# A change to a kernel

A Trainium2 kernel in raw Bass. Each change is traced through the code before it is run; then its result is given, and at the end why.

## The inputs

The reference program's inputs, by name, type and shape:

~~~text
x: float32 [4, 512, 512]
ctx_512: float32 [4, 512, 128]
L0_xattn_W_k: float32 [128, 128]
L0_xattn_b_k: float32 [128]
L0_xattn_ln_gamma: float32 [512]
L0_xattn_ln_beta: float32 [512]
L0_ffn_w_gate: float32 [2048, 512]
L0_ffn_w_up: float32 [2048, 512]
L0_ffn_w_down: float32 [512, 2048]
L1_ffn_gate_w: float32 [512, 8]
L1_ffn_w0: float32 [8, 512, 1024]
L1_ffn_w1: float32 [8, 512, 1024]
L1_ffn_wo: float32 [8, 1024, 512]
L1_ffn_decoder_segment_ids: int32 [4, 512]
L1_ffn_decoder_positions: int32 [4, 512]
~~~

## The kernel

This version passes the check below. Parts that the changes do not touch are left out, as marked.

~~~python
import math
from contextlib import ExitStack
import concourse.bass as bass
import numpy as np
from concourse import mybir
F32 = mybir.dt.float32
F32R = mybir.dt.float32r
BF16 = mybir.dt.bfloat16
I32 = mybir.dt.int32
ALU = mybir.AluOpType
ACT = mybir.ActivationFunctionType
AX = mybir.AxisListType
P = 128
BATCH, SEQ, D = 4, 512, 512
TILES = BATCH * SEQ // P
ST = SEQ // P
DC = D // P
CTX = 128
FF = 2048
FC = FF // P
HEADS, KVH, HD = 32, 8, 16
GROUP = HEADS // KVH
EXPERTS, MOE = 8, 1024
MTILES = 2 * TILES + EXPERTS - 1
ROWS = MTILES * P
EPS_SCORE, EPS_LN, EPS_Q = 1e-6, 1e-5, 1e-5
SCORE_SCALE = D ** -0.5
MAGIC = 1.5 * 2.0 ** 23
HAD_D, HAD_FF = 1.0 / math.sqrt(D), 1.0 / math.sqrt(FF)
class Count:
    def __init__(self, eng, sem, carrier=None):
        self.eng, self.sem, self.n, self.loops, self.carrier = eng, sem, 0, [], carrier
    def enter(self, i, per):
        self.loops.append((i, per, self.n))
    def leave(self, times):
        _, per, before = self.loops.pop()
        assert self.n - before == per, (self.n - before, per)
        self.n = before + per * times
    def inc(self, instruction):
        instruction.then_inc(self.sem, 1)
        self.n += 1
    def wait(self):
        value = self.n
        for i, per, _ in self.loops:
            value = value + i * per
        self.eng.wait_ge(self.sem, value)
        if self.carrier is not None:
            self.eng.sem_inc(self.carrier, 1)
    def step(self, instruction):
        self.inc(instruction)
        self.wait()
class Map:
    def __init__(self, nc, start, end):
        self.nc, self.start, self.at, self.end = nc, start, start, end
    def again(self):
        self.at = self.start
    def tile(self, name, shape, dtype=F32):
        size = int(np.prod(shape[1:])) * mybir.dt.size(dtype)
        t = self.nc.alloc_sbuf_tensor_at(name, list(shape), dtype, offset=self.at)
        self.at += (size + 31) // 32 * 32
        assert self.at <= self.end, (name, self.at - self.end)
        return t
def network(nc, x, ctx_512, w_k, b_k, ln_gamma, ln_beta, w_gate, w_up, w_down, gate_w, w0, w1, wo,
            c_ident, c_hadamard, c_before, c_routing, out):
    with ExitStack() as stack:
        def sem(name):
            return stack.enter_context(nc.semaphore(name))
        first = (nc.sbuf_base + 63) // 64 * 64
        keep = Map(nc, first, first + 37 * 1024)
        X = keep.tile("x_tiles", [P, TILES * D])
        ident = keep.tile("ident", [P, P])
        ident_b = keep.tile("ident_bf16", [P, P], BF16)
        st6 = keep.tile("ln_stats6", [P, ST * 6])
        mv = keep.tile("ln_mean_var", [P, ST * 2])
        var_eps = keep.tile("ln_var_eps", [P, ST])
        rstd = keep.tile("ln_rstd", [P, ST])
        half_neg = keep.tile("minus_half", [P, ST])
        magic = keep.tile("magic", [P, 1])
        ones = keep.tile("ones", [P, P])
        silu_first = keep.tile("silu_first", [P, 1])
        abs_sum = keep.tile("weight_abs_sum", [P, 3])
        w_mean = keep.tile("weight_scale", [P, 3])
        w_thr = keep.tile("weight_threshold", [P, 3])
        w_nthr = keep.tile("weight_neg_threshold", [P, 3])
        st6_all = keep.tile("stats6_all", [P, TILES * 6])
        mv_all = keep.tile("mean_var_all", [P, TILES * 2])
        ve_all = keep.tile("var_eps_all", [P, TILES])
        rstd_all = keep.tile("rstd_all", [P, TILES])
        half_neg_all = keep.tile("minus_half_all", [P, TILES])
# ... lines 90 to 92 left out
        raw = [big.tile(f"raw_weight{i}", [P, FF * D // P]) for i in range(2)]
        wgu_t = [big.tile(f"{n}_ternary_t", [P, DC * FF], BF16) for n in ("gate", "up")]
        wd_t = big.tile("down_ternary_t", [P, FC * D], BF16)
        big.again()
        Y = big.tile("inner_t", [P, FC * SEQ])
        Z = big.tile("inner_half_rotated_t", [P, FC * SEQ])
        big.again()
        Y_lo = big.tile("inner_rotated_t_second", [P, FC * SEQ], F32R)
        Z_hi = big.tile("inner_rotated_t_first", [P, FC * SEQ], F32R)
        big.again()
        h_lo = big.tile("normed_tiles_t_second", [P, ST * D], F32R)
        neg = [small.tile(f"below_threshold{i}", [P, 512], BF16) for i in range(2)]
        tern = [small.tile(f"ternary_rows{i}", [P, 512], BF16) for i in range(2)]
        small.start = small.at
        a_p = small.tile("normed_tokens", [P, ST * D])
        a_pt = small.tile("normed_t", [P, DC * SEQ])
        ctx_t = small.tile("context_t", [CTX, BATCH * SEQ])
        kv_t = small.tile("kv_t", [CTX, SEQ])
        kv = small.tile("kv_tokens", [P, ST * CTX])
        o_t = small.tile("pair_product_t", [CTX, SEQ])
        gamma = small.tile("gamma_rows", [P, SEQ])
        beta = small.tile("beta_rows", [P, SEQ])
        wk_sb = small.tile("w_k", [CTX, CTX])
        wk_t = small.tile("w_k_t", [CTX, CTX])
        bk_col = small.tile("b_k_column", [CTX, 1])
        a_e = small.tile("score_exp", [P, ST * SEQ])
        a_mx = small.tile("score_neg_max", [P, ST])
        a_sum = small.tile("score_exp_sum", [P, ST])
        a_rs = small.tile("score_exp_rsum", [P, ST])
        keep_small = small.at
        a_z = small.tile("score_normed", [P, ST * SEQ])
        small.at = keep_small
        ctx_raw = small.tile("context_tokens", [P, TILES * CTX])
        small.again()
        h_b = small.tile("normed_or_scaled_tokens", [P, ST * D])
        here = small.at
        h_hi = small.tile("normed_tiles_t_first", [P, ST * D], F32R)
        small.at = here
        z_s = [small.tile("inner_rotated_rows0", [P, FF])]
        had = small.tile("hadamard", [P, DC * D], F32R)
        diag = small.tile("token_scale_diagonals", [P, ST * P])
        scale_rows = small.tile("token_scale_rows", [P, SEQ])
        q_b = small.tile("quantised_tokens", [P, FF], BF16)
        q_t = small.tile("quantised_t", [P, DC * SEQ], BF16)
        g_s = [small.tile(f"gate_scaled{i}", [P, SEQ]) for i in range(2)]
        g_silu = [small.tile(f"gate_silu{i}", [P, SEQ]) for i in range(2)]
        z_s.append(Map(nc, small.at - 4 * 4 * SEQ, small.at).tile("inner_rotated_rows1", [P, FF]))
        h_n = small.tile("normed_tokens_of_batch", [P, ST * D])
        q2_t = Map(nc, first_small, first_small + 4096).tile("inner_quantised_t", [P, FC * P], BF16)
        am = small.tile("abs_max", [P, ST])
        am_c = small.tile("abs_max_clipped", [P, ST])
        am_r = small.tile("abs_max_reciprocal", [P, ST])
        fac = small.tile("quantise_factor", [P, ST])
        tok_scale = small.tile("token_scale", [P, ST])
        inner_scale = small.tile("inner_scale", [P, ST])
        am2 = small.tile("inner_abs_max", [P, ST])
        am2_c = small.tile("inner_abs_max_clipped", [P, ST])
        am2_r = small.tile("inner_abs_max_reciprocal", [P, ST])
        fac2 = small.tile("inner_quantise_factor", [P, ST])
        deq = small.tile("inner_dequantise", [P, ST])
# ... lines 153 to 155 left out
        ctx_c = dims_at.tile("context_tokens_again", [P, TILES * CTX])
        dims = [dims_at.tile(f"dims_of_tokens{i}", [P, SEQ]) for i in range(2)]
        dims_hi = [dims_at.tile(f"dims_first{i}", [P, SEQ], F32R) for i in range(2)]
        dims_lo = [dims_at.tile(f"dims_second{i}", [P, SEQ], F32R) for i in range(2)]
        qn = dims_at.tile("query_normed", [P, ST * D])
        v_u = [(keep if i < 4 else small).tile(f"value_and_one{i}", [P, ST * 32]) for i in range(8)]
        prob = [small.tile(f"probabilities{i}", [P, GROUP * SEQ]) for i in range(2)]
        q_r = [small.tile(f"query_rows{i}", [P, 2 * SEQ], F32R) for i in range(4)]
        k_r = [small.tile(f"key_rows{i}", [P, SEQ], F32R) for i in range(4)]
        att_t = [small.tile(f"attended_t{i}", [P, SEQ]) for i in range(2)]
        nm = [small.tile(f"neg_max{i}", [P, ST * GROUP]) for i in range(2)]
        nm_parts = small.tile("neg_max_parts", [P, P], F32R)
        nm_t = [small.tile(f"neg_max_rows{i}", [32, P], F32R) for i in range(2)]
        att_r = small.tile("attended_rsum", [P, ST * GROUP])
        att_n = [small.tile(f"attended_normed{i}", [P, ST * GROUP * HD]) for i in range(2)]
        zero_rows = small.tile("zero_rows", [P, D])
        BLOCK = DC * MOE
        w_r = Map(nc, first, small.end).tile("expert_weight_parts", [P, (small.start - first) // 4 + 2 * BLOCK], F32R)
        W_IN = [[(big.start - first) // 4, (big.start - first) // 4 + 2 * BLOCK],
                [0, (small.start - first) // 4]]
        WO_RAW = W_IN[0][1] + 2 * BLOCK
        WO = WO_RAW + BLOCK
        def block(name, column):
            at = first + 4 * column
            return Map(nc, at, at + 4 * BLOCK).tile(name, [P, BLOCK])
# ... lines 181 to 183 left out
        X2 = big.tile("x_tiles_again", [P, TILES * D])
        small.again()
        xn = small.tile("normed_all", [P, TILES * D])
        here = small.at
        x_in = [small.tile(f"sorted_tokens{i}", [P, D]) for i in range(2)]
        x_hi = small.tile("sorted_tokens_t_first", [P, D], F32R)
        x_lo = small.tile("sorted_tokens_t_second", [P, D], F32R)
        h_d = small.tile("expert_inner", [P, MOE])
        h_hi_d = small.tile("expert_inner_t_first", [P, MOE], F32R)
        h_lo_d = small.tile("expert_inner_t_second", [P, MOE], F32R)
        y_out = [small.tile(f"expert_out{i}", [P, D]) for i in range(2)]
        routed, small = small, Map(nc, here, small.at)
        xn_t = [small.tile(f"normed_all_t{i}", [P, D]) for i in range(4)]
        past_end = small.tile("past_end", [1, MTILES * EXPERTS])
        mt = {n: small.tile(f"tile_{n}", [1, MTILES]) for n in ("expert", "half", "parity")}
        mt_i = {n: small.tile(f"tilei_{n}", [1, MTILES], I32) for n in ("expert", "half")}
        gw = small.tile("router_weights", [P, DC * EXPERTS])
        before = small.tile("strictly_before", [P, P])
        num_e = small.tile("expert_numbers", [P, TILES * EXPERTS])
        num_tile = small.tile("tile_numbers", [1, MTILES * EXPERTS])
        lg = small.tile("logits", [P, TILES * EXPERTS])
        top = small.tile("logits_sorted", [P, TILES * EXPERTS])
        chosen = [small.tile(f"chosen{k}", [P, TILES * EXPERTS]) for k in range(2)]
        both = small.tile("chosen_either", [P, TILES * EXPERTS])
        running = small.tile("running_counts", [P, (TILES + 1) * EXPERTS])
        slot_e = small.tile("slot_by_expert", [P, TILES * EXPERTS])
        picked = [small.tile(f"slot_picked{k}", [P, TILES * EXPERTS]) for k in range(2)]
        slot_f = [small.tile(f"slot_f32_{k}", [P, TILES]) for k in range(2)]
        small = routed
        slot = [small.tile(f"slot{k}", [P, TILES], I32) for k in range(2)]
        gap = small.tile("logit_gap", [P, TILES])
        gap_e = small.tile("logit_gap_exp", [P, TILES])
        gap_1 = small.tile("softmax_sum", [P, TILES])
        top_w = [small.tile(f"top_weight{k}", [P, TILES]) for k in range(2)]
        row8 = {n: small.tile(f"experts_{n}", [P, EXPERTS]) for n in ("tiles", "end", "first")}
        row8_i = {n: small.tile(f"experts_{n}_int", [P, EXPERTS], I32) for n in ("count", "tiles", "wait")}
        plan = small.tile("tile_plan", [1, 3 * MTILES], I32)
        sorted_x = nc.dram_tensor("sorted_x", (ROWS, D), F32, kind="Internal").ap()
        sorted_y = nc.dram_tensor("sorted_y", (ROWS, D), F32, kind="Internal").ap()
        query_d = nc.dram_tensor("query_rows_of_units", (BATCH * KVH, 2, 2, 3, HD, SEQ), F32, kind="Internal").ap()
        key_d = nc.dram_tensor("key_rows_of_units", (BATCH * KVH, 3, HD, SEQ), F32, kind="Internal").ap()
        psum = stack.enter_context(nc.psum_tensor("psum", [P, 8 * 512], F32))
        bank = [psum[:, 512 * i:512 * i + 512] for i in range(8)]
        bank_b = [b.bitcast(BF16) for b in bank]
        def tiles(buf, i, n=1, width=D):
            return buf[:, bass.ds(i * width, n * width)]
# ... lines 230 to 268 left out
        d_got = [sem(f"d_got{i}") for i in range(8)]
        d_out = sem("d_out")
        def tile_loop(eng, step):
            step(0, 0)
            step(1, 1)
            step(2, 0)
            with eng.Fori(1, (MTILES - 3) // 2) as r:
                step(2 * r + 1, 1)
                step(2 * r + 2, 0)
            step(MTILES - 2, 1)
            step(MTILES - 1, 0)
        def token_tile(buf, st):
            return buf[:].rearrange("p (c n) -> p c n", c=FC)[:, :, st * P:(st + 1) * P]
        HALVES = slice(0, FC // 2), slice(FC // 2, FC)
        def static(i):
            return isinstance(i, int)
        UNITS = BATCH * KVH
        CTX_CHUNK = 4
        def there(u):
            return 0 <= u < UNITS
        chunk_at = {-2: [(0, 1)], -1: [(0, 2)], 1: [(0, 3)]}
# ... lines 290 to 307 left out
        def ring(job):
            return psum[:, 1024 * place[job]:1024 * place[job] + 1024]
        def rows_loaded(m):
            return c_rows[m % 4], 4 * 16 * (m // 4 + 1)
        def neg_max_loaded(m):
            return c_nmd[m % 4], 2 * 16 * (m // 4 + 1)
        def chunk_written(n):
            return c_wr[n % 2], 3 * 16 * (n // 2 + 1)
        ZEROED = MTILES // 3
        def w_in_loaded(e):
            return ld_w[e % 2], 32 * (e // 2 + 1) + (96 if e % 2 == 0 else 0)
        def wo_loaded(e):
            return ld_wo, 16 * (e + 1) + 48
        block = stack.enter_context(nc.Block())
        @block.sync
        def _(sp):
# ... lines 324 to 345 left out
            def chunk_rows(b, chunk):
                n = chunk_n[(b, chunk)]
                sp.wait_ge(c_hl, n + 1)
                for part in range(3):
                    if chunk == CTX_CHUNK:
                        to = key_d[KVH * b:KVH * b + KVH, part]
                        of = dims_hi[n % 2] if part < 2 else dims_lo[n % 2]
                    else:
                        u = KVH * b + 2 * chunk
                        to = query_d[u:u + 2, :, :, part].rearrange("u c h d n -> (u c h) d n")
                        of = dims_lo[n % 2] if part == 1 else dims_hi[n % 2]
                    sp.dma_start(to, of[:].bitcast(F32)).then_inc(c_wr[n % 2], 16)
# ... lines 358 to 370 left out
            def neg_max_rows(m):
                sp.wait_ge(c_nsb, m + 1)
                for h in range(2):
                    row = 64 * h + 3 * HD
                    sp.dma_start(q_r[m % 4][row:row + 2, :].bitcast(F32).rearrange("p (t n) -> p t n", n=P),
                                 nm_t[m % 2][16 * h:16 * h + 16, :].bitcast(F32)).then_inc(c_nmd[m % 4], 16)
            def first_expert(piece):
                if piece < 8:
                    i, k = piece // 4, piece % 4
                    sp.dma_start(w_in_raw[0][i][:, k * MOE:(k + 1) * MOE], (w0, w1)[i][0, k * P:(k + 1) * P, :]).then_inc(ld_w[0], 16)
                else:
                    k = 2 * (piece - 8)
                    sp.dma_start(wo_raw[:, k * D:(k + 2) * D].rearrange("p (k m) -> p k m", k=2),
                                 wo[0, k * P:(k + 2) * P, :].rearrange("(k p) m -> p k m", p=P)).then_inc(ld_wo, 16)
            def zero_fill(piece):
                if piece == 0:
                    sp.wait_ge(d_zero, 1)
                n = 3 * P
                sp.dma_start(sorted_x[n * piece:n * piece + n, :].rearrange("(t p) c -> p t c", p=P),
                             zero_rows[:].rearrange("p (t c) -> p t c", t=1).broadcast_to([P, 3, D])).then_inc(d_zf, 16)
            for u in range(-3, UNITS):
                if u == -3:
                    chunk_rows(0, CTX_CHUNK)
                    chunk_rows(0, 0)
                for chunk in chunk_at.get(u - 1, []):
                    chunk_rows(*chunk)
                if there(u + 3):
                    unit_rows(u + 3)
                if there(u + 1):
                    neg_max_rows(u + 1)
                if 0 <= u - 2 < 12:
# ... lines 402 to 404 left out
            def load_w_in(e, i):
                sp.dma_start(w_in_raw[e % 2][i][:].rearrange("p (k m) -> p k m", k=DC),
                             (w0, w1)[i][e, :, :].rearrange("(k p) m -> p k m", p=P)).then_inc(ld_w[e % 2], 16)
            def load_wo(e):
                sp.dma_start(wo_raw[:].rearrange("p (k m) -> p k m", k=MOE // P),
                             wo[e, :, :].rearrange("(k p) m -> p k m", p=P)).then_inc(ld_wo, 16)
            sp.wait_ge(c_x, UNITS)
            sp.wait_ge(d_zf, 16 * ZEROED)
            sp.dma_start(gw[:].rearrange("p (k e) -> p k e", k=DC), gate_w.rearrange("(k p) e -> p k e", p=P)).then_inc(ld_d, 16)
# ... lines 414 to 440 left out
        def _(pool):
# ... lines 442 to 445 left out
            def inverse_root(n):
                pool.wait_ge(ln_var, n)
                nc.gpsimd.tensor_tensor(rstd[:], var_eps[:], half_neg[:], ALU.pow).then_inc(ln_rstd, 1)
            def phase_a(b):
                inverse_root(2 * b + 1)
                inverse_root(2 * b + 2)
                for st in range(ST):
                    pool.wait_ge(a_simz, b * ST + st + 1)
                    z = a_z[:, st * SEQ:(st + 1) * SEQ]
                    c.step(nc.gpsimd.tensor_tensor(z, z, gamma[:], ALU.mult))
                    nc.gpsimd.tensor_tensor(z, z, beta[:], ALU.add).then_inc(a_zg, 1)
            def phase_b(b):
                for a in range(2):
                    with pool.Fori(0, 4) as i:
                        pool.wait_ge(b_y, 2 + b * FC + a * 8 + 2 * i + 2)
                        pool.sem_inc(pool_waited, 1)
                        y0, y1 = (Y[:, bass.ds((8 * a + i + 4 * h) * SEQ, SEQ)] for h in range(2))
                        nc.gpsimd.tensor_tensor(Z[:, bass.ds((8 * a + i) * SEQ, SEQ)], y0, y1, ALU.add).then_inc(b_half, 1)
                        nc.gpsimd.tensor_tensor(Z[:, bass.ds((8 * a + i + 4) * SEQ, SEQ)], y0, y1, ALU.subtract).then_inc(b_half, 1)
                for st in range(1, ST):
                    pool.wait_ge(b_zhi, b * (ST + 1) + 2 + st)
# ... lines 467 to 469 left out
            def phase_c(c):
# ... lines 471 to 485 left out
                dims_split(0, 0)
                for u in range(-2, UNITS + 1):
                    if there(u + 2):
                        values(u + 2)
                    for chunk in chunk_at.get(u - 1, []):
                        dims_split(*chunk)
                    if u > 0 and u % KVH == 2 and u // KVH + 1 < BATCH:
                        normed_queries(u // KVH + 1)
                    if there(u - 1):
                        add_attended(u - 1)
                    if u in (26, 27, 28, 29):
# ... lines 497 to 499 left out
            def normed_queries(b):
                if b:
                    pool.wait_ge(c_xt, chunk_n[(b - 1, 3)] + 1)
                for st in range(ST):
                    i = b * ST + st
                    nc.gpsimd.tensor_scalar(qn[:, st * D:(st + 1) * D], X[:, i * D:(i + 1) * D], mv_all[:, 2 * i:2 * i + 1],
                                            rstd_all[:, i:i + 1], ALU.subtract, ALU.mult).then_inc(c_qn, 1)
            def dims_split(b, chunk):
                n = chunk_n[(b, chunk)]
                if n >= 2:
                    pool.wait_ge(*chunk_written(n - 2))
                pool.wait_ge(c_xs, n + 1)
                c.step(nc.gpsimd.tensor_copy(dims_hi[n % 2][:], dims[n % 2][:]))
                nc.gpsimd.tensor_tensor(dims_lo[n % 2][:], dims[n % 2][:], dims_hi[n % 2][:], ALU.subtract).then_inc(c_hl, 1)
            def values(m):
                b, j = m // KVH, m % KVH
                if m == 0:
                    pool.wait_ge(ld_ctx2, 16)
                if m >= KVH:
                    pool.wait_ge(c_pv, ST * (m - KVH + 1))
                cx = ctx_c[:, b * ST * CTX:(b + 1) * ST * CTX].rearrange("p (t c) -> p t c", c=CTX)[:, :, j * HD:(j + 1) * HD]
                nc.gpsimd.tensor_copy(v_u[j][:].rearrange("p (t c) -> p t c", c=32)[:, :, 0:HD], cx).then_inc(c_v, 1)
            def add_attended(u):
                b, j = u // KVH, u % KVH
                pool.wait_ge(c_eo, u + 1)
                xs = X[:, b * ST * D:(b + 1) * ST * D].rearrange("p (t c) -> p t c", c=D)[:, :, j * 64:(j + 1) * 64]
                nc.gpsimd.tensor_tensor(xs, xs, att_n[u % 2][:].rearrange("p (t c) -> p t c", t=ST), ALU.add).then_inc(c_x, 1)
            def phase_d():
                pool.wait_ge(c_x, UNITS)
                pool.wait_ge(c_var, 2)
                nc.gpsimd.tensor_tensor(rstd_all[:], ve_all[:], half_neg_all[:], ALU.pow).then_inc(c_rstd, 1)
                pool.wait_ge(d_xn, TILES)
                wo_split(0)
                pool.wait_ge(d_zf, 16 * ZEROED)
                pool.wait_ge(d_slot, 2)
                for t in range(TILES):
                    for k in range(2):
                        pool.indirect_dma_start(out=sorted_x, out_offset=bass.IndirectOffsetOnAxis(ap=slot[k][:, t:t + 1], axis=0),
                                                in_=xn[:, t * D:(t + 1) * D], in_offset=None).then_inc(d_sc, 16)
                pool.wait_ge(d_sc, 2 * TILES * 16)
                pool.wait_ge(d_plan, 1)
                for e in range(1, EXPERTS):
                    w_in_split(e, 0)
                    w_in_split(e, 1)
                    end = pool.value_load(row8_i["wait"][0:1, e - 1:e], min_val=1, max_val=MTILES + 1)
                    pool.wait_ge(e_wo, end)
                    pool.sem_inc(pool_waited, 1)
                    wo_split(e)
                pool.wait_ge(e_st[0], 16 * ((MTILES + 1) // 2))
                pool.wait_ge(e_st[1], 16 * (MTILES // 2))
                for t in range(TILES):
                    if t >= 8:
                        pool.wait_ge(d_out, 2 * (t - 8) + 2)
                    for k in range(2):
                        pool.indirect_dma_start(out=xn[:, (2 * t + k) % 16 * D:((2 * t + k) % 16 + 1) * D], out_offset=None,
                                                in_=sorted_y,
                                                in_offset=bass.IndirectOffsetOnAxis(ap=slot[k][:, t:t + 1], axis=0)).then_inc(d_got[t % 8], 16)
            def half_split(raw, at, h, done, counts):
                s = h * BLOCK // 2
                w = raw[:, s:s + BLOCK // 2]
                first_part = w_r[:, at + s:at + s + BLOCK // 2]
                c.step(nc.gpsimd.tensor_copy(first_part, w))
                last = nc.gpsimd.tensor_tensor(w_r[:, at + BLOCK + s:at + BLOCK + s + BLOCK // 2], w, first_part, ALU.subtract)
                if counts:
                    last.then_inc(done, 1)
            def w_in_ready(e):
                pool.wait_ge(*w_in_loaded(e))
                pool.sem_inc(pool_waited, 1)
            def w_in_split(e, i):
                w_in_ready(e)
                for h in range(2):
                    half_split(w_in_raw[e % 2][i], W_IN[e % 2][i], h, w_in_parts, h)
            def wo_split(e):
                pool.wait_ge(*wo_loaded(e))
                pool.sem_inc(pool_waited, 1)
                for h in range(2):
                    half_split(wo_raw, WO, h, wo_parts, 1)
            pool.wait_ge(pool_const, 3)
            pool.wait_ge(ld_const, 5 * 16)
            nc.gpsimd.tensor_copy(ident_b[:], ident[:]).then_inc(pool_const, 1)
            with pool.Fori(0, BATCH) as b:
# ... lines 581 to 591 left out
        def _(act):
            def context_t():
                for b in range(BATCH):
                    act.wait_ge(ctx_t_ps, b + 1)
                    nc.scalar.activation(ctx_t[:, b * SEQ:(b + 1) * SEQ], bank[b], ACT.Copy).then_inc(ctx_t_sb, 1)
                act.wait_ge(ctx_t_ps, BATCH + 1)
                nc.scalar.activation(wk_t[:], bank[4][:, 0:CTX], ACT.Copy).then_inc(ctx_t_sb, 1)
# ... lines 599 to 621 left out
            def weight_abs(w):
                act.wait_ge(ld_raw[w], 16)
                if w:
                    act.wait_ge(w_abs, w)
                nc.scalar.activation(wd_t[:], raw[w % 2][:], ACT.Abs, accum_out=abs_sum[:, w:w + 1]).then_inc(w_abs, 1)
            def weight_rows(b, start, end):
                for u in range(start, end if b else start):
                    w = b - 1
                    if w < 2:
                        place = wgu_t[w][:].rearrange("p (k f) -> p k f", k=DC)[:, :, u * P:(u + 1) * P]
                    else:
                        hc, q = u // 4, u % 4
                        place = wd_t[:].rearrange("p (f h) -> p f h", f=FC)[:, 4 * q:4 * q + 4, hc * P:(hc + 1) * P]
                    act.wait_ge(w_tp, 2 + w * FC + u + 1)
                    nc.scalar.activation(place, t_view(3), ACT.Copy).then_inc(w_evac, 1)
            def t_view(n):
                return bank_b[n][:, 0:512].rearrange("p (k n) -> p k n", k=4)
            def phase_b(b):
# ... lines 640 to 655 left out
                def first_part(st):
                    if st == 0:
                        for h, half in enumerate(HALVES):
                            act.wait_ge(b_rot, 2 * b * ST + h + 1)
                            if h == 0:
                                act.wait_ge(b_rot, 2 * b * ST + 2)
                            nc.scalar.activation(token_tile(Z_hi, st)[:, half], token_tile(Y, st)[:, half], ACT.Copy).then_inc(b_zhi, 1)
                        return
                    act.wait_ge(b_rot, 2 * (b * ST + st) + 2)
                    nc.scalar.activation(token_tile(Z_hi, st), token_tile(Y, st), ACT.Copy).then_inc(b_zhi, 1)
                def transposed(n):
                    act.wait_ge(b_tr, 1 + n + 1)
                    nc.scalar.activation(q2_t[:], psum[:, 0:1024].bitcast(BF16), ACT.Copy).then_inc(b_q2ts, 1)
# ... lines 669 to 671 left out
                for st in range(ST):
# ... lines 673 to 675 left out
                    for g in range(4):
                        if g == 3 and st > 0:
                            transposed(n - 1)
                        act.wait_ge(b_z, 4 * n + g + 1)
# ... lines 680 to 687 left out
            def chunk_out(b, chunk):
                n = chunk_n[(b, chunk)]
                act.wait_ge(c_xt, n + 1)
                if n >= 2:
                    act.wait_ge(c_hl, n - 1)
                nc.scalar.activation(dims[n % 2][:], ring(("chunk", (b, chunk)))[:, 0:SEQ], ACT.Copy).then_inc(c_xs, 1)
            def attended_out(u):
                act.wait_ge(c_pv, ST * (u + 1))
                if u >= 2:
                    act.wait_ge(c_at, u - 1)
                nc.scalar.activation(att_t[u % 2][:], bank[7], ACT.Copy).then_inc(c_oe, 1)
            def attention(u):
                for t in range(ST):
                    if there(u):
                        for i in range(4):
                            n = 16 * u + 4 * t + i
# ... lines 704 to 706 left out
                            nc.scalar.activation(prob[t % 2][:, i * SEQ:(i + 1) * SEQ], bank[4 + n % 3], ACT.Exp,
                                                 scale=HD ** -0.5).then_inc(c_e, 1)
                    if t == 0 and there(u - 1):
                        attended_out(u - 1)
                    if t == 2:
                        for chunk in chunk_at.get(u, []):
                            chunk_out(*chunk)
            def phase_d():
# ... lines 715 to 722 left out
                def load(i, parity):
                    act.wait_ge(e_xtr, i + 1)
                    nc.scalar.dma_start(x_in[parity][:], sorted_x[bass.ds(i * P, P), :]).then_inc(e_ld[parity], 16)
                def store(i, parity):
                    act.wait_ge(e_y, i + 2)
                    nc.scalar.dma_start(sorted_y[bass.ds(i * P, P), :], y_out[parity][:]).then_inc(e_st[parity], 16)
                def x_first(i):
                    act.wait_ge(e_xtr, 2 + i + 1)
                    nc.scalar.activation(x_hi[:], bank[4], ACT.Copy).then_inc(e_xh, 1)
                def step(i, parity):
                    if not static(i) or i + 2 < MTILES:
                        load(i + 2, parity)
                    for half in range(2):
                        act.wait_ge(e_gu, 2 * i + half + 1)
                        act.wait_ge(e_htr, 2 * i + half + 1)
                        nc.scalar.activation(h_d[:, half * 512:(half + 1) * 512], bank[2 * half], ACT.Silu).then_inc(e_silu, 1)
                    if not static(i) or i + 1 < MTILES:
                        x_first(i + 1)
                    for half in range(2):
                        act.wait_ge(e_htr, 2 + 2 * i + half + 1)
                        nc.scalar.activation(h_hi_d[:, half * 512:(half + 1) * 512], bank[5 + half], ACT.Copy).then_inc(e_hh, 1)
                    if not static(i) or i > 0:
                        store(i - 1, 1 - parity)
                act.wait_ge(d_sc, 2 * TILES * 16)
# ... lines 747 to 751 left out
            def phase_c():
                chunk_out(0, CTX_CHUNK)
                chunk_out(0, 0)
                for u in range(-2, UNITS + 1):
                    attention(u)
            act.sem_inc(b_tq2, 1)
# ... lines 758 to 770 left out
        def _(dve):
            c = Count(dve, dve_step)
            def layer_norm(b, out_tiles, group, written):
                norm_statistics(b)
                norm_tokens(b, out_tiles, group, written)
            def norm_statistics(b):
                for st in range(ST):
                    c.inc(nc.vector.bn_stats(st6[:, 6 * st:6 * st + 6], tiles(X, b * ST + st)))
                c.wait()
                c.inc(nc.vector.memset(var_eps[:, 0:1], 1.0))
                for st in range(ST):
                    c.inc(nc.vector.bn_aggr(mv[:, 2 * st:2 * st + 2], st6[:, 6 * st:6 * st + 6]))
                c.wait()
                nc.vector.tensor_scalar(var_eps[:], mv[:, 1:2 * ST:2], 1.0, EPS_LN, ALU.mult, ALU.add).then_inc(ln_var, 1)
            def norm_tokens(b, out_tiles, group, written):
                dve.wait_ge(ln_rstd, group)
                for st in range(ST):
                    nc.vector.tensor_scalar(out_tiles[:, st * D:(st + 1) * D], tiles(X, b * ST + st),
                                            mv[:, 2 * st:2 * st + 1], rstd[:, st:st + 1],
                                            ALU.subtract, ALU.mult).then_inc(written, 1)
            def phase_a(b):
# ... lines 792 to 800 left out
                nc.vector.tensor_scalar(var_eps[:], mv[:, 1:2 * ST:2], SCORE_SCALE ** 2, EPS_SCORE,
                                        ALU.mult, ALU.add).then_inc(ln_var, 1)
                dve.wait_ge(ln_rstd, 2 * b + 2)
                c.step(nc.vector.tensor_scalar(a_rs[:], rstd[:], SCORE_SCALE, None, ALU.mult))
# ... lines 805 to 818 left out
                for st in range(ST):
                    xt = tiles(X, b * ST + st)
                    nc.vector.scalar_tensor_tensor(out=xt, in0=a_e[:, st * SEQ:(st + 1) * SEQ], scalar=a_rs[:, st:st + 1],
                                                   in1=xt, op0=ALU.mult, op1=ALU.add).then_inc(a_done, 1)
                if b < 3:
                    weight_scale(b)
            def weight_scale(w):
                dve.wait_ge(w_tot, w + 1)
                c.step(nc.vector.tensor_scalar(w_mean[:, w:w + 1], bank[3][:, w:w + 1], 1.0 / (FF * D), EPS_Q, ALU.mult, ALU.max))
                c.inc(nc.vector.tensor_scalar(w_thr[:, w:w + 1], w_mean[:, w:w + 1], 0.5, None, ALU.mult))
                c.step(nc.vector.tensor_scalar(w_nthr[:, w:w + 1], w_mean[:, w:w + 1], -0.5, None, ALU.mult))
            def ternary(w, unit, src, h):
                dve.wait_ge(w_tp, unit + 1)
                c.step(nc.vector.tensor_scalar(neg[h][:], src, w_nthr[:, w:w + 1], None, ALU.is_lt))
                nc.vector.scalar_tensor_tensor(out=tern[h][:], in0=src, scalar=w_thr[:, w:w + 1], in1=neg[h][:],
                                               op0=ALU.is_gt, op1=ALU.subtract).then_inc(w_tern, 1)
            def weight_rows(b, start, end):
                for u in range(start, end if b else start):
                    w = b - 1
                    ternary(w, w * FC + u, raw[w % 2][:, u * 512:(u + 1) * 512], u % 2)
            def phase_b(b, more):
# ... lines 840 to 875 left out
                def second_stage(st):
                    x0, x1 = token_tile(Z, st)[:, 0:8], token_tile(Z, st)[:, 8:16]
                    nc.vector.tensor_tensor(token_tile(Y, st)[:, 0:8], x0, x1, ALU.add).then_inc(b_rot, 1)
                    nc.vector.tensor_tensor(token_tile(Y, st)[:, 8:16], x0, x1, ALU.subtract).then_inc(b_rot, 1)
                dve.wait_ge(b_half, (b + 1) * FC)
# ... lines 881 to 886 left out
                for st in range(ST + 1):
# ... lines 888 to 901 left out
                    if st > 0:
                        dve.wait_ge(b_dn, n)
                        xt = tiles(X, n - 1)
                        nc.vector.scalar_tensor_tensor(out=xt, in0=bank[2 + (st - 1) % 2], scalar=deq[:, st - 1:st], in1=xt,
                                                       op0=ALU.mult, op1=ALU.add).then_inc(b_x, 1)
                        dve.wait_ge(b_x, n)
                        if more and st == 2:
# ... lines 909 to 931 left out
            def neg_max_split(m):
                parts = nm_parts[:, 0:32].rearrange("p (h a c) -> p h a c", h=2, a=2)
                of_head = nm[m % 2][:].rearrange("p (h c) -> p h c", h=2)
                dve.wait_ge(c_red, 8 * (m + 1))
                dve.wait_ge(c_nt, m)
                c.step(nc.vector.tensor_copy(parts[:, :, 0, :], of_head))
                nc.vector.tensor_tensor(parts[:, :, 1, :], of_head, parts[:, :, 0, :], ALU.subtract).then_inc(c_np, 1)
            def neg_max_out(m):
                dve.wait_ge(c_nt, m + 1)
                if m >= 2:
                    dve.wait_ge(*neg_max_loaded(m - 2))
                nc.vector.tensor_copy(nm_t[m % 2][:], ring(("negmax", m))[0:32, 0:P]).then_inc(c_nsb, 1)
            def normed_attended(u):
                dve.wait_ge(c_at, u + 1)
                o = ring(("attended", u))[:, 0:SEQ].rearrange("p (n c) -> p n c", c=32)
                r = att_r[:].rearrange("p (n c) -> p n c", c=1)
                c.step(nc.vector.reciprocal(r, o[:, :, HD:HD + 1]))
                if u >= 2:
                    dve.wait_ge(c_x, u - 1)
                nc.vector.tensor_tensor(att_n[u % 2][:].rearrange("p (n c) -> p n c", c=HD), o[:, :, 0:HD],
                                        r.broadcast_to([P, ST * GROUP, HD]), ALU.mult).then_inc(c_eo, 1)
                dve.wait_ge(c_eo, u + 1)
            def last_statistics(t):
                dve.wait_ge(c_x, KVH * (t // ST + 1))
                c.inc(nc.vector.bn_stats(st6_all[:, 6 * t:6 * t + 6], X[:, t * D:(t + 1) * D]))
            def phase_d():
# ... lines 958 to 961 left out
                c.wait()
                nc.vector.tensor_scalar(ve_all[:], mv_all[:, 1:2 * TILES:2], 1.0, EPS_LN, ALU.mult, ALU.add).then_inc(c_var, 1)
                dve.wait_ge(c_rstd, 2)
                for t in range(TILES):
# ... lines 966 to 973 left out
                def by_tile(a, e=EXPERTS):
                    return a.rearrange("p (t e) -> p t e", e=e)
# ... lines 976 to 978 left out
                for k in range(2):
# ... lines 980 to 987 left out
                    c.step(nc.vector.tensor_tensor(by_tile(chosen[k][:]), by_tile(num_e[:]), number, ALU.is_equal))
                nc.vector.tensor_tensor(both[:], chosen[0][:], chosen[1][:], ALU.add).then_inc(d_both, 1)
                c.inc(nc.vector.memset(running[:, 0:EXPERTS], 0.0))
                n = TILES * EXPERTS
# ... lines 992 to 1010 left out
                for k in range(2):
                    c.step(nc.vector.tensor_tensor(picked[k][:], slot_e[:], chosen[k][:], ALU.mult))
                    c.step(nc.vector.tensor_reduce(by_tile(slot_f[k][:], 1), by_tile(picked[k][:]), AX.X, ALU.add))
                    nc.vector.tensor_copy(slot[k][:], slot_f[k][:]).then_inc(d_slot, 1)
                plan_tiles()
                dve.wait_ge(d_gap_e, 1)
# ... lines 1017 to 1032 left out
                def x_second(i):
                    dve.wait_ge(e_xh, i + 1)
                    nc.vector.tensor_tensor(x_lo[:], bank[4], x_hi[:], ALU.subtract).then_inc(e_xl, 1)
                def move_y(i, parity):
                    dve.wait_ge(e_wo, i + 2)
                    if not (static(i) and i < 2):
                        dve.wait_ge(e_st[parity], 8 * (i - parity))
                    nc.vector.tensor_copy(y_out[parity][:], bank[7]).then_inc(e_y, 1)
# ... lines 1041 to 1044 left out
                for t in range(TILES):
                    xt = X2[:, t * D:(t + 1) * D]
                    dve.wait_ge(d_got[t % 8], 32 * (t // 8 + 1))
                    for k in range(2):
                        nc.vector.scalar_tensor_tensor(out=xt, in0=xn[:, (2 * t + k) % 16 * D:((2 * t + k) % 16 + 1) * D],
                                                       scalar=top_w[k][:, t:t + 1], in1=xt, op0=ALU.mult,
                                                       op1=ALU.add).then_inc(d_out, 1)
                        dve.wait_ge(d_out, 2 * t + k + 1)
            def plan_tiles():
                def by_mt(a, e=EXPERTS):
                    return a.rearrange("p (t e) -> p t e", e=e)
                def over_tiles(a):
                    return a.rearrange("p (t e) -> p t e", t=1).broadcast_to([1, MTILES, EXPERTS])
                c.inc(nc.vector.tensor_scalar(row8_i["wait"][0:1, :], row8["end"][0:1, :], 1.0, None, ALU.add))
                num = by_mt(num_tile[:])
                c.step(nc.vector.tensor_tensor(by_mt(past_end[:]), num, over_tiles(row8["end"][0:1, :]), ALU.is_ge))
# ... lines 1061 to 1066 left out
                c.step(nc.vector.scalar_tensor_tensor(out=mt["parity"][:], in0=mt["half"][:], scalar=-2.0, in1=mt["expert"][:],
                                                      op0=ALU.mult, op1=ALU.add))
                for i in range(2):
                    c.step(nc.vector.tensor_scalar(plan3[:, :, i:i + 1], by_mt(mt["parity"][:], 1), float(W_IN[1][i] - W_IN[0][i]),
                                                   float(W_IN[0][i]), ALU.mult, ALU.add))
                nc.vector.tensor_scalar(plan3[:, :, 2:3], by_mt(mt["expert"][:], 1), 2.0, 1.0, ALU.mult, ALU.add).then_inc(d_plan, 1)
            def phase_c():
                c.wait()
                for t in range(TILES):
                    c.inc(nc.vector.bn_aggr(mv_all[:, 2 * t:2 * t + 2], st6_all[:, 6 * t:6 * t + 6]))
                c.wait()
                nc.vector.tensor_scalar(ve_all[:], mv_all[:, 1:2 * TILES:2], 1.0, EPS_LN, ALU.mult, ALU.add).then_inc(c_var, 1)
                for k in k_r:
                    nc.vector.memset(k[:].bitcast(F32), 1.0).then_inc(c_ones, 1)
                nc.vector.memset(nm_parts[:].bitcast(F32), 0.0).then_inc(c_ones, 1)
                dve.wait_ge(c_ones, 5)
                for u in range(-2, UNITS + 1):
                    attention(u)
                for t in range(TILES - ST, TILES):
# ... lines 1086 to 1107 left out
        def _(pe):
            def context_t():
                pe.wait_ge(ld_ctx, 16)
                for b in range(BATCH):
                    for t in range(ST):
                        last = nc.tensor.transpose(bank[b][:, t * P:(t + 1) * P],
                                                   ctx_raw[:, (b * ST + t) * CTX:(b * ST + t + 1) * CTX], ident[:])
                    last.then_inc(ctx_t_ps, 1)
                nc.tensor.transpose(bank[4][:, 0:CTX], wk_sb[:], ident[:]).then_inc(ctx_t_ps, 1)
            def phase_a(b):
                nc.tensor.matmul(bank[2], wk_t[:], ctx_t[:, bass.ds(b * SEQ, SEQ)], start=True, stop=True).then_inc(a_kvt, 1)
                for st in range(ST):
                    pe.wait_ge(a_normed, b * ST + st + 1)
# ... lines 1121 to 1149 left out
            def weight_rows(b, start, end):
                for u in range(start, end if b else start):
                    unit = (b - 1) * FC + u
                    pe.wait_ge(w_tern, unit + 1)
                    if unit:
                        pe.wait_ge(w_evac, unit)
                    for j in range(4):
                        last = nc.tensor.transpose(bank_b[3][:, j * P:(j + 1) * P], tern[u % 2][:, j * P:(j + 1) * P], ident_b[:])
                    last.then_inc(w_tp, 1)
            def phase_b(b):
                def rotate(st):
                    pe.wait_ge(b_lo, b * ST + st + 1)
                    for k in range(DC):
                        for part, h in enumerate((h_hi, h_lo)):
                            last = nc.tensor.matmul(bank[4 + st], h[:, st * D + k * P:st * D + (k + 1) * P], had[:, k * D:(k + 1) * D],
                                                    start=(k + part == 0), stop=(k + part == DC))
                    last.then_inc(b_fw, 1)
# ... lines 1167 to 1189 left out
                for a in range(2):
                    with pe.Fori(0, 4) as i:
# ... lines 1192 to 1194 left out
                        for w, (freed, ready) in enumerate(((b_g, b_gp), (b_y, b_up))):
                            for h in range(2):
                                pe.wait_ge(freed, n + h + 1)
                                for k in range(DC):
                                    last = nc.tensor.matmul(bank[2 * w + h], wgu_t[w][:, bass.ds(k * FF + (8 * a + i + 4 * h) * P, P)],
                                                            q_t[:, k * SEQ:(k + 1) * SEQ], start=(k == 0), stop=(k == DC - 1))
                                last.then_inc(ready, 1)
                pe.wait_ge(b_y, 2 + (b + 1) * FC)
                def quantised_transposed(n):
                    pe.wait_ge(b_q2, 1 + n)
                    for j in range(FC):
                        last = nc.tensor.transpose(bank_b[j // 8][:, (j % 8) * P:(j % 8 + 1) * P],
                                                   q_b[:, j * P:(j + 1) * P], ident_b[:])
                    last.then_inc(b_tr, 1)
                for st in range(ST + 1):
                    n = b * ST + st
                    if st < ST:
                        if st > 0:
                            pe.wait_ge(b_zlo, (ST - 1) * b + st)
                        for g in range(4):
                            if st == 0 and g % 2 == 0:
                                pe.wait_ge(b_zlo0, 2 * b + g // 2 + 1)
                            if g == 3 and st > 0:
                                quantised_transposed(n)
                            pe.wait_ge(b_zc, 4 * n + g + 1)
# ... lines 1220 to 1236 left out
            def take(job, done, value):
                if held[place[job]] is not None:
                    pe.wait_ge(*held[place[job]])
                held[place[job]] = (done, value)
# ... lines 1241 to 1253 left out
            def maximum(m, i, h, first):
                p, st = i // ST, i % ST
                job = ("max", (m, i))
                if first:
                    if i == 0:
                        pe.wait_ge(*rows_loaded(m))
                    take(job, c_red, 8 * m + i + 1)
                rows = slice(64 * h, 64 * h + 3 * HD)
                done = nc.tensor.matmul(ring(job)[:, h * SEQ:(h + 1) * SEQ], q_r[m % 4][rows, p * SEQ + st * P:p * SEQ + (st + 1) * P],
                                        k_r[m % 4][rows, :], start=True, stop=True)
                if not first:
                    done.then_inc(c_mx, 1)
            def neg_max_transposed(m):
                job = ("negmax", m)
                pe.wait_ge(c_np, m + 1)
                take(job, c_nsb, m + 1)
                nc.tensor.transpose(ring(job)[:, 0:P], nm_parts[:].bitcast(F32), ident[:]).then_inc(c_nt, 1)
            def attended_transposed(u):
                job = ("attended", u)
                pe.wait_ge(c_oe, u + 1)
                take(job, c_eo, u + 1)
                for t in range(ST):
                    last = nc.tensor.transpose(ring(job)[:, t * P:(t + 1) * P], att_t[u % 2][:, t * P:(t + 1) * P], ident[:])
                last.then_inc(c_at, 1)
            def score(u, t, p, h):
                n = 16 * u + 4 * t + 2 * p + h
                if t == 0 and p == 0 and h == 0:
                    pe.wait_ge(*neg_max_loaded(u))
                if n >= 3:
                    pe.wait_ge(c_e, n - 2)
                rows = slice(64 * h, 64 * h + 3 * HD + 2)
                nc.tensor.matmul(bank[4 + n % 3], k_r[u % 4][rows, t * P:(t + 1) * P],
                                 q_r[u % 4][rows, p * SEQ:(p + 1) * SEQ], start=True, stop=True).then_inc(c_s, 1)
            def attend(k):
                u, t = k // ST, k % ST
                pe.wait_ge(c_e, 4 * k + 4)
                if t == 0:
                    pe.wait_ge(c_v, u + 1)
                    pe.wait_ge(c_oe, u)
                for h in range(GROUP):
                    last = nc.tensor.matmul(bank[7][32 * h:32 * h + 32, :], v_u[u % KVH][:, t * 32:(t + 1) * 32],
                                            prob[t % 2][:, h * SEQ:(h + 1) * SEQ], start=(t == 0), stop=(t == ST - 1))
                last.then_inc(c_pv, 1)
            def attention(u):
                for t in range(ST):
                    for p in range(2):
                        for h in range(2):
                            if there(u):
                                score(u, t, p, h)
                            if there(u + 2):
                                maximum(u + 2, 2 * t + p, 1 - h, h == 0)
                    k = ST * u + t - 1
                    if 0 <= k < ST * UNITS and (there(u) or t == 0):
                        attend(k)
                    if t == 0 and there(u + 1):
                        neg_max_transposed(u + 1)
                    if t == 1 and there(u - 1):
                        attended_transposed(u - 1)
                    if t == 2:
                        for chunk in chunk_at.get(u, []):
                            chunk_transposed(*chunk)
            def phase_c():
                pe.wait_ge(c_const, 17)
                chunk_transposed(0, CTX_CHUNK)
                chunk_transposed(0, 0)
                for u in range(-2, UNITS + 1):
                    attention(u)
            def phase_d():
                def logits(t):
                    pe.wait_ge(d_trs, t + 1)
                    for k in range(DC):
                        last = nc.tensor.matmul(bank[0][:, t * EXPERTS:(t + 1) * EXPERTS], xn_t[t % 4][:, k * P:(k + 1) * P],
                                                gw[:, k * EXPERTS:(k + 1) * EXPERTS], start=(k == 0), stop=(k == DC - 1))
                    last.then_inc(d_lg, 1)
                pe.wait_ge(ld_d, 4 * 16)
                for t in range(TILES):
                    pe.wait_ge(d_xn, t + 1)
                    if t >= 4:
# ... lines 1332 to 1344 left out
                def transpose_x(i, parity):
                    pe.wait_ge(e_ld[parity], 8 * (i - parity) + 16)
                    for k in range(DC):
                        last = nc.tensor.transpose(bank[4][:, k * P:(k + 1) * P], x_in[parity][:, k * P:(k + 1) * P], ident[:])
                    last.then_inc(e_xtr, 1)
                def down(i):
                    first_step = first_of_expert(i)
                    pe.wait_ge(e_hl, 2 * i + 2)
                    pe.wait_ge(e_y, i + 1)
                    for k in range(MOE // P):
                        if k % 4 == 0:
                            pe.wait_ge(wo_parts, first_step + k // 4)
                        last = products(bank[7], h_hi_d, h_lo_d, k * P, WO + k * D, k == 0, k == MOE // P - 1)
                    last.then_inc(e_wo, 1)
                def first_of_expert(i):
                    return pe.value_load(plan[0:1, bass.ds(3 * i + 2, 1)], min_val=1, max_val=2 * EXPERTS - 1)
                def products(out_bank, hi, lo, at, w_at, start, stop):
                    cols = slice(at, at + P)
                    nc.tensor.matmul(out_bank, hi[:, cols], w_r[:, bass.ds(w_at, 512)], start=start, stop=False)
                    nc.tensor.matmul(out_bank, hi[:, cols], w_r[:, bass.ds(w_at + BLOCK, 512)], start=False, stop=False)
                    return nc.tensor.matmul(out_bank, lo[:, cols], w_r[:, bass.ds(w_at, 512)], start=False, stop=stop)
                def step(i, parity):
                    at = [pe.value_load(plan[0:1, bass.ds(3 * i + w, 1)], min_val=0, max_val=max(W_IN[0][w], W_IN[1][w]))
                          for w in range(2)]
                    first_step = first_of_expert(i)
                    pe.wait_ge(e_xl, i + 1)
                    for half in range(2):
# ... lines 1372 to 1377 left out
                        last.then_inc(e_gu, 1)
                    if not static(i) or i + 1 < MTILES:
                        transpose_x(i + 1, 1 - parity)
                    if not static(i) or i > 0:
                        down(i - 1)
                    for half in range(2):
# ... lines 1384 to 1409 left out
def constants():
    h = np.ones((1, 1), np.float32)
    while h.shape[0] < D:
        h = np.block([[h, h], [h, -h]]).astype(np.float32)
    hadamard = h.reshape(DC, P, D).transpose(1, 0, 2).reshape(P, DC * D)
    before = np.triu(np.ones((P, P), np.float32), 1)
    routing = np.zeros((2, 512), np.float32)
    routing[0, :TILES * EXPERTS] = np.tile(EXPERTS - np.arange(EXPERTS), TILES)
    routing[1, :MTILES * EXPERTS] = np.repeat(np.arange(MTILES), EXPERTS)
    return {"c_ident": np.eye(P, dtype=np.float32), "c_hadamard": np.ascontiguousarray(hadamard, np.float32),
            "c_before": before, "c_routing": routing}
_INS = ["x", "ctx_512", "L0_xattn_W_k", "L0_xattn_b_k", "L0_xattn_ln_gamma", "L0_xattn_ln_beta", "L0_ffn_w_gate",
        "L0_ffn_w_up", "L0_ffn_w_down", "L1_ffn_gate_w", "L1_ffn_w0", "L1_ffn_w1", "L1_ffn_wo"]
def kernel(**inputs):
# ... lines 1424 to 1427 left out
    for name, a in [(n, inputs[n]) for n in _INS] + list(constants().items()):
        a = np.ascontiguousarray(a)
        arrays[f"in_{name}"] = a
        args.append(nc.dram_tensor(f"in_{name}", a.shape, mybir.dt.from_np(a.dtype), kind="ExternalInput").ap())
    args.append(nc.dram_tensor("out", (BATCH, SEQ, D), F32, kind="ExternalOutput").ap())
# ... lines 1433 to 1436 left out
~~~

## The check

Each version is built for the chip and then run in the instruction-level simulator with its race detector on. The run must end, and the outputs must be finite and agree with the reference within bounds. A version can fail by a data race, a semaphore race, a deadlock, NaN or inf, wrong values, a read of memory that it has not written, or a refusal by the build. The simulator fills memory that was never written with NaN and refuses most reads of bytes that still belong to an earlier tile.

## Change 1, to the kernel above

~~~diff
--- before.py
+++ after.py
@@ -553,7 +553,7 @@
                     for k in range(2):
                         pool.indirect_dma_start(out=xn[:, (2 * t + k) % 16 * D:((2 * t + k) % 16 + 1) * D], out_offset=None,
                                                 in_=sorted_y,
-                                                in_offset=bass.IndirectOffsetOnAxis(ap=slot[k][:, t:t + 1], axis=0)).then_inc(d_got[t % 8], 16)
+                                                in_offset=bass.IndirectOffsetOnAxis(ap=slot[k][:, t:t + 1], axis=0), compute_op=ALU.add).then_inc(d_got[t % 8], 16)
             def half_split(raw, at, h, done, counts):
                 s = h * BLOCK // 2
                 w = raw[:, s:s + BLOCK // 2]
~~~

### Trace

1. The diff has one hunk. In `phase_d` on the Pool queue, the final gather from `sorted_y` into `xn` gains `compute_op=ALU.add`. It touches the destination slots `(2*t + k) % 16` of `xn`, 512 fp32 columns each. The source `sorted_y`, the index columns `slot[k][:, t:t + 1]` and the semaphores `d_got[t % 8]` and `d_out` stay as they were. Shapes and counts are unchanged.

2. Operand legality. Source and destination are both fp32, `sorted_y` lies in DRAM and `xn` in SBUF. The issuing queue is Pool. The Trainium skill (DMA: Bandwidth & Descriptors) ties per-element accumulate to SWDGE, so Pool is the right queue. Its warning about repeated indices concerns a scatter's destination. Here the indices select the source, and each destination element is named once per DMA. Whether the builder takes the keyword on a gather is not visible in the printed lines, and no printed rule refuses it.

3. Does adding create an unordered access? An accumulate now reads its destination as well as writing it, and the same skill page demands that earlier accesses of those bytes be finished. For t=0, k=0 the slot is 0. The scatter reads of `xn` end before `pool.wait_ge(d_sc, 2 * TILES * 16)`, which is 512. Stores of the experts' results end before the waits on `e_st[0]` and `e_st[1]`: MTILES = 2*16+7 = 39, so 16*20 = 320 and 16*19 = 304. For t=7, k=1 the slot is 15 and the same waits hold.

4. Middle and last trips. At t=8 the slots are 0 and 1 again, and Pool waits `d_out` at 2*(8-8)+2 = 2. DVE raises `d_out` to 2 only after both `scalar_tensor_tensor` reads for t=0. Before these it waited `d_got[0]` at 32, the full 16 from each of two gathers. So the gather of t=0 has landed and been consumed. At t=15 the slots are 14 and 15, the wait is 16, and t=7 is consumed. The two gathers sharing one `d_got` write different slots, and DVE waits for their sum of 32. Every earlier access of a slot is ordered, so the race suspicion closes on `pool.wait_ge(d_out, 2 * (t - 8) + 2)` for the second round.

5. What bytes lie in slots 0 to 15 when the first gathers read them? `xn` is placed right after `small.again()`, at `small.start`, with 16*512*4 = 32768 bytes per partition. `w_r` spans `(small.start - first) // 4 + 2 * BLOCK` columns from `first`. BLOCK is 4*1024 = 4096, so its last 8192 columns are the 32768 bytes from `small.start`. `W_IN[1][1]` is `(small.start - first) // 4`, which is that region, provided the left-out lines do not move `small.start`.

6. Consequently the normed tokens are no longer there. For odd e, `w_in_split(e, 1)` writes the first parts of w1 to the first 4096 columns and the remainders to the next 4096. The last writer is e=7. Slots 0 to 7 therefore hold w1 first parts and slots 8 to 15 hold the small remainders. These are written by `half_split` for every expert in `range(1, EXPERTS)`, so the address holds written, finite data. The Pool writes of e=7 precede the gathers: their use is closed through `w_in_parts`, the expert steps and the `e_st` waits, and the plain gather already had to be ordered after them as an overwrite. Part of PE's `step` is left out, so that link is taken only as far as the printed waits show.

7. Value for t=0: slot 0 becomes w1 part + `sorted_y[slot[0]]`. DVE multiplies the whole sum by `top_w[0]` and adds it to `X2`. The w1 term belongs nowhere in the result. No memset of `xn` stands between the `e_st` waits and the gather loop, and the loop itself contains none.

8. Does the second round recover? At t=8, slot 0 still holds the t=0 sum, since DVE only reads it as `in0` and writes `xt`. The accumulate yields w1 part + y(token tile 0) + y(token tile 8). Likewise t=15, k=1 yields remainder + y(tile 7) + y(tile 15). So tiles 8 to 15 all receive another tile's expert output. Even if step 5's overlap were different, this error remains. All terms are finite and only two gathers pile on one slot, so no overflow follows.

9. Could the overlapping names give a refused read? The kernel places buffers at explicit offsets and reuses addresses throughout. The first-round read touches bytes written under `expert_weight_parts`, which leaves a small chance of a memory complaint. The certain consequence is arithmetic.

10. Weighing: semaphore counts, queue choice and ordering all hold, so race and hang are unlikely. A build refusal of the accumulate on a gather is possible but unsupported. Stale contents entering every accumulated slot are certain on every schedule, with a whole foreign expert output in half of the token tiles. The forecast is finite but wrong outputs.

Verdict before the run: it gives wrong values (chance of passing: 3 in 100).

### Result

The version read memory that it had not written, or went out of bounds.

~~~text
RuntimeError: Attempt to read data for sbuf tensor normed_all_170 (id: 127) accessed memory that's potentially conflicting with
  - expert_weight_parts_163 (line 59, 
~~~

## Trying a fix

Step 9 names the refused read; steps 5 to 8 the stale bytes. The cut message's `normed_all_170` (id 127) is `xn`; `expert_weight_parts_163` (line 59, in `Map.tile`) is `w_r`. `compute_op=ALU.add` now reads each slot, so both slots need completed zeroing every trip, after the `d_out` wait.

~~~diff
--- before.py
+++ after.py
@@ -551,4 +551,5 @@
                     if t >= 8:
                         pool.wait_ge(d_out, 2 * (t - 8) + 2)
+                    c.step(nc.gpsimd.memset(xn[:, 2 * t % 16 * D:(2 * t % 16 + 2) * D], 0.0))
                     for k in range(2):
                         pool.indirect_dma_start(out=xn[:, (2 * t + k) % 16 * D:((2 * t + k) % 16 + 1) * D], out_offset=None,
~~~

Each `memset` makes 1024 columns of `xn` written zeros, and `c.step` waits for it before Pool issues the two accumulating gathers. The `e_st` waits free the first sixteen slots from the expert matmuls; `d_out` frees the reused ones from DVE. Zero plus the row gives the plain gather's value. No space is added. The risks are the sixteen extra counts on Pool's step semaphore, whose set-up is left out, and the simulator's handling of an accumulating gather. Chance of passing: 86 in 100.

The patched version passed the check.

The run confirms that zeroed slots let the accumulating gathers pass; the patched version was not run on a chip. That the `e_st` waits free the first sixteen slots from the expert matmuls rests in part on left-out lines of the expert loop; the run, with its race detector on, reported nothing there. The patch cures the fault: each `memset` writes both slots under the name `xn` and completes before Pool issues the trip's two gathers, and stale sums from t - 8 go too. It keeps `compute_op=ALU.add`, though adding to zero gives what the plain gather gave, and it costs a `memset` and a wait on every trip.

## Why change 1 failed

The deciding rule, that most reads of bytes still belonging to an earlier tile are refused, comes from the check, and the message shows that this read is one of them. Before the change the plain gather only overwrote each slot, under the name `xn`, before DVE read it.

A chip would be harmed too (not run): slots 0 to 7 would add w1 parts and slots 8 to 15 their remainders, and from t = 8 each slot would also add the tile t - 8 output.

The trace in hindsight. Steps 5, 7 and 8 hold, and step 6 names the last writer rightly. Its "for every expert in `range(1, EXPERTS)`" is too wide, since only odd experts write at `W_IN[1][1]`, as its own second sentence says. The deciding error is in step 9, "leaves a small chance of a memory complaint", and step 10 repeats it by ranking arithmetic first. It was assumed that written, finite bytes satisfy the checker whichever name wrote them, although step 5 had already placed `w_r` on the bytes at `small.start`. The refusal comes at the read, before any output is compared, so the wrong values are never reported. Reuse of addresses elsewhere was no support: in this gather the plain form writes under the name `xn` first, while the accumulate reads first. Step 3 treated the destination read only as a matter of ordering; ownership belonged beside it. Step 4's counts of `d_out` and `d_got` are right, and the patched version relies on that `d_out` wait before it zeroes a reused slot, but they do not settle who owns slot 0 at its first read.

To carry over. When a plain DMA into a reused SBUF address becomes an accumulating one, treat its destination as a read and ask under which tensor name those bytes were last written; the simulator refuses a foreign name at that read, before wrong values can be compared.
